# Re-timed second phase: a third feature buffer, paired early output tiles, and reordered q, layernorm and G-copy work across all engines

A Trainium2 kernel in raw Bass, reviewed for correctness before it was run.

## The reference

~~~python
import numpy as np
import jax
import jax.numpy as jnp
def _softmax(x, axis=-1):
    return jax.nn.softmax(x, axis=axis)
def _gelu(x):
    return jax.nn.gelu(x, approximate=True)
def _silu(x):
    return jax.nn.silu(x)
def _sigmoid(x):
    return jax.nn.sigmoid(x)
def _layernorm(x, axis=-1, eps=1e-05):
    m = jnp.mean(x, axis=axis, keepdims=True)
    v = jnp.var(x, axis=axis, keepdims=True)
    return (x - m) / jnp.sqrt(v + eps)
def _scatter_add(tgt, idx, src, axis=0):
    return tgt.at[idx].add(src)
def _segment_sum(src, seg, n):
    return jax.ops.segment_sum(src, seg, n)
kernel_name = 'mk_seq_preln_d1_jaxref_r4_2c2511'
def setup_inputs(seed: int=0):
    np.random.seed(seed)
    _w = jnp.asarray
    def _L0_attn_setup():
        import jax, jax.numpy as jnp
        import numpy as np
        B, N, D = (4, 1024, 256)
        H, DH = (16, 64)
        EPS = 1e-06
        key = jax.random.key(seed)
        ks = jax.random.split(key, 6)
        s = 1.0 / np.sqrt(D)
        return {'x': jax.random.normal(ks[0], (B, N, D), dtype=jnp.float32), 'Wq': jax.random.normal(ks[1], (D, H * DH), dtype=jnp.float32) * s, 'Wk': jax.random.normal(ks[2], (D, H * DH), dtype=jnp.float32) * s, 'Wv': jax.random.normal(ks[3], (D, H * DH), dtype=jnp.float32) * s, 'Wo': jax.random.normal(ks[4], (H * DH, D), dtype=jnp.float32) * s, 'bo': jnp.zeros((D,), dtype=jnp.float32)}
    _L0_attn_in = _L0_attn_setup()
    def _L0_ffn_setup():
        import jax, jax.numpy as jnp
        import numpy as np
        import math
        BETA = 0.9
        THRESHOLD = 1.0
        NUM_STEPS = 5
        ALPHA = 2.0
        @jax.custom_vjp
        def spike_fn(u):
            return (u > 0).astype(u.dtype)
        def _spike_fwd(u):
            return (spike_fn(u), u)
        def _spike_bwd(u, g):
            s = jnp.pi / 2.0 * ALPHA * u
            return (g * (ALPHA / 2.0) / (1.0 + s * s),)
        spike_fn.defvjp(_spike_fwd, _spike_bwd)
        key = jax.random.key(seed)
        k1, k2, k3 = jax.random.split(key, 3)
        n_embd = 256
        x = jax.random.normal(k1, (4, 512, n_embd), dtype=jnp.float32)
        W_fc = jax.random.normal(k2, (4 * n_embd, n_embd), dtype=jnp.float32) / math.sqrt(n_embd)
        W_proj = jax.random.normal(k3, (n_embd, 4 * n_embd), dtype=jnp.float32) / math.sqrt(4 * n_embd)
        return {'x': x, 'W_fc': W_fc, 'W_proj': W_proj}
    _L0_ffn_in = _L0_ffn_setup()
    _d = {'L0_attn_x': _L0_attn_in['x'], 'L0_attn_Wq': _L0_attn_in['Wq'], 'L0_attn_Wk': _L0_attn_in['Wk'], 'L0_attn_Wv': _L0_attn_in['Wv'], 'L0_attn_Wo': _L0_attn_in['Wo'], 'L0_attn_bo': _L0_attn_in['bo'], 'L0_ffn_W_fc': _L0_ffn_in['W_fc'], 'L0_ffn_W_proj': _L0_ffn_in['W_proj']}
    _x0 = _d['L0_attn_x']
    _d['L0_attn_x'] = jax.random.normal(jax.random.fold_in(jax.random.key(seed), 1), (4, 2048, 256), dtype=_x0.dtype)
    del _x0
    return _d
def reference(L0_attn_x, L0_attn_Wq, L0_attn_Wk, L0_attn_Wv, L0_attn_Wo, L0_attn_bo, L0_ffn_W_fc, L0_ffn_W_proj):
    def _L0_attn_ref(x, Wq, Wk, Wv, Wo, bo):
        import jax, jax.numpy as jnp
        import numpy as np
        B, N, D = (4, 1024, 256)
        H, DH = (16, 64)
        EPS = 1e-06
        def split_heads(t):
            b, n, _ = t.shape
            return t.reshape(b, n, H, DH).transpose(0, 2, 1, 3)
        q = split_heads(x @ Wq)
        k = split_heads(x @ Wk)
        v = split_heads(x @ Wv)
        q = jax.nn.elu(q) + 1.0
        k = jax.nn.elu(k) + 1.0
        k_sum = k.sum(axis=2)
        z = jnp.einsum('bhnd,bhd->bhn', q, k_sum)[..., None] + EPS
        kv = jnp.einsum('bhnd,bhne->bhde', k, v)
        out = jnp.einsum('bhnd,bhde->bhne', q, kv) / z
        out = out.transpose(0, 2, 1, 3).reshape(x.shape[0], x.shape[1], H * DH)
        return out @ Wo + bo
    def _L0_ffn_ref(x, W_fc, W_proj):
        import jax, jax.numpy as jnp
        import numpy as np
        import math
        BETA = 0.9
        THRESHOLD = 1.0
        NUM_STEPS = 5
        ALPHA = 2.0
        @jax.custom_vjp
        def spike_fn(u):
            return (u > 0).astype(u.dtype)
        def _spike_fwd(u):
            return (spike_fn(u), u)
        def _spike_bwd(u, g):
            s = jnp.pi / 2.0 * ALPHA * u
            return (g * (ALPHA / 2.0) / (1.0 + s * s),)
        spike_fn.defvjp(_spike_fwd, _spike_bwd)
        h = jnp.square(jax.nn.relu(jnp.einsum('bsd,fd->bsf', x, W_fc)))
        y = jnp.einsum('bsf,df->bsd', h, W_proj)
        def step(mem, _):
            reset = jax.lax.stop_gradient(spike_fn(mem - THRESHOLD))
            mem_new = BETA * mem + y - reset * THRESHOLD
            spk = spike_fn(mem_new - THRESHOLD)
            return (mem_new, spk)
        mem0 = jnp.zeros_like(y)
        _, spks = jax.lax.scan(step, mem0, None, length=NUM_STEPS)
        return jnp.sum(spks, axis=0) / NUM_STEPS
    x = L0_attn_x
    x = x + _L0_attn_ref(_layernorm(x, axis=-1), L0_attn_Wq, L0_attn_Wk, L0_attn_Wv, L0_attn_Wo, L0_attn_bo)
    x = x + _L0_ffn_ref(_layernorm(x, axis=-1), L0_ffn_W_fc, L0_ffn_W_proj)
    return x
_drawn_inputs = setup_inputs
def setup_inputs(seed=0):
    import zlib
    import numpy as np
    out = dict(_drawn_inputs(seed))
    spreads = {'L0_attn_bo': (0.0, 0.1)}
    factors = {'L0_attn_Wq': 3.478}
    for name, (base, spread) in spreads.items():
        noise = np.random.default_rng([zlib.crc32(name.encode()), seed]).standard_normal(out[name].shape)
        drawn = base * np.exp(spread * noise) if base else spread * noise
        out[name] = jnp.asarray(drawn.astype(out[name].dtype))
    for name, factor in factors.items():
        out[name] = (out[name] * factor).astype(out[name].dtype)
    return out
~~~

## The kernel before

This version passed the check below.

Parts that the change does not touch are left out, as marked.

~~~python
from contextlib import ExitStack
import concourse.bass as bass
import numpy as np
from concourse import mybir
ACT = mybir.ActivationFunctionType
ALU = mybir.AluOpType
AX = mybir.AxisListType
F32 = mybir.dt.float32
F16 = mybir.dt.float16
P = 128
HI, LO = 0, 1
PRODUCTS = ((HI, HI), (HI, LO), (LO, HI))
LN_EPS = 1e-5
EXP_LN_SET = 6
Z_EPS = 1e-6
QK_SCALE = 16.0
FC_SCALE = 16.0
PROJ_SCALE = 256.0
QN_SCALE = 256.0
M_SCALE = 64.0
def spike_thresholds(beta=0.9, threshold=1.0, steps=5):
    f = np.float32
# ... lines 23 to 43 left out
def build(nc, x_in, Wq_in, Wk_in, Wv_in, Wo_in, bo_in, Wfc_in, Wproj_in, out):
    B, N, D = x_in.shape
    HD = Wq_in.shape[1]
    F = Wfc_in.shape[0]
    DH = 64
    H = HD // DH
    C2 = D // P
    PAIRS = HD // P
    FB = F // P
    TILES = B * N // P
    BT = TILES // B
    CHUNKS = TILES // 4
    HALF = 512
    assert (D, HD, F, N) == (256, 1024, 1024, 2048)
    THRESHOLDS = spike_thresholds()
    x_rows = x_in.rearrange("b n d -> (b n) d")
    out_rows = out.rearrange("b n d -> (b n) d")
    xT_spill = nc.dram_tensor("xT_spill", [TILES * P, 2 * D], F16).ap()
    ks_rows = nc.dram_tensor("ks_rows", [B, HD], F32).ap()
    ctx = ExitStack()
    with ctx:
        def sb(name, shape, dt):
            return ctx.enter_context(nc.sbuf_tensor(name, shape, dt))
        def sem(name):
            return ctx.enter_context(nc.semaphore(name))
# ... lines 69 to 82 left out
        x2 = sb("x2", [P, 16 * D], F32)
        wo = x2[:, 8 * D:8 * D + PAIRS * D].rearrange("p (j n) -> p j n", j=PAIRS)
        wv = sb("wv", [P, C2, HD], F32)
        xn2T = sb("xn2T", [P, 2, 2 * C2, HALF], F16)
        wk = xn2T[:, :, :, :].rearrange("p a b c -> p (a b c)").rearrange("p (h c n) -> p h c n", h=2, c=C2)
        h_f = sb("h_f", [P, 4, HALF], F32)
        kvT = h_f[:, 0:2, :]
        q_early_even = h_f[:, 2:4, :].rearrange("p a b -> p (a b)")
        h_r = sb("h_r", [P, 2, HALF], F32)
        q_early_odd = h_r[:, :, :].rearrange("p a b -> p (a b)")
        q16_early = gT[:, B - 1, :, :].rearrange("p c n -> p (c n)").bitcast(F16).rearrange(
            "p (s h n) -> p s h n", s=2, h=2)
        qT_early = m_all[:, (B - 1) * 2 * PAIRS * D:].rearrange("p (s k n) -> p s k n", s=2, n=P)
        feat = sb("feat", [P, 2, HD], F32)
        feat16 = sb("feat16", [P, 2, 2, HD], F16)
        xnat = sb("xnat", [P, 4, 2, D], F16)
        xT = sb("xT", [P, 4, 2 * C2, P], F16)
        x_t = sb("x_t", [P, 4, D], F32)
        xn = sb("xn", [P, 2, D], F32)
        out_t = sb("out_t", [P, 4, D], F32)
        spikes = sb("spikes", [P, D], F32)
        xT_early = spikes[:, :].bitcast(F16).rearrange("p (a n) -> p a n", n=P)
        bo_all = sb("bo_all", [P, D], F32)
# ... lines 106 to 120 left out
        proj = ctx.enter_context(nc.psum_tensor("proj", [P, 2, HD], F32))
        acc = ctx.enter_context(nc.psum_tensor("acc", [P, 4, HALF], F32))
# ... lines 123 to 164 left out
        block = ctx.enter_context(nc.Block())
        def live(n):
            return 0 <= n < TILES
        def rows(n):
            return slice(n * P, (n + 1) * P)
        def x2_at(n):
            return x2[:, n % 16 * D:(n % 16 + 1) * D]
        def m_at(b, part, j):
            o = b * (2 * PAIRS * D) + (part * PAIRS + j) * D
            return m_all[:, o:o + D]
        def ks_at(b):
            return ks_all[:, b * HD:(b + 1) * HD]
        def k_feat(n):
            return feat[:, n % 4, :] if n % 4 < 2 else x2[:, (n % 4 - 2) * HD:(n % 4 - 1) * HD]
        EARLY = 4
        def q_feat(n):
            if n < EARLY:
                return q_early_odd if n % 2 else q_early_even
            return feat[:, n % 2, :]
        def q_half(n, part):
            return q16_early[:, n % 2, part, :] if n < EARLY else feat16[:, n % 2, part, :]
        def q_both(n):
            halves = q16_early[:, n % 2, :, :] if n < EARLY else feat16[:, n % 2, :, :]
            return halves.rearrange("p h n -> p (h n)")
        def qT_at(n):
            return qT_early[:, n, :, :] if n < 2 else qT[:, n % 4, :, :]
        def y_at(n):
            return acc[:, 1 - (n % 2 if n >= TILES - 8 else 0), 0:D]
        M_JOBS = 2
        def in_order(b):
            return [("kv", b, 0)] + [("m", b, i) for i in range(M_JOBS)]
        JOBS = [job for b in range(B) for job in in_order(b)]
        GUESTS = {20: ("kv", 0, 0), 22: ("m", 0, 0), 24: ("m", 0, 1), 27: ("q", 0), 33: ("q", 1),
                  36: ("kv", 1, 0), 38: ("m", 1, 0), 40: ("m", 1, 1), 44: ("q", 2), 49: ("q", 3),
                  52: ("kv", 2, 0), 54: ("m", 2, 0), 56: ("m", 2, 1)}
        Q_GUESTS = {guest[1]: n for n, guest in GUESTS.items() if guest[0] == "q"}
        def q_guest(n, after):
            return next((tile for tile, at in Q_GUESTS.items() if at + after == n), None)
        USERS = [("k", 0)]
# ... lines 204 to 208 left out
        USERS += [("q", n) for n in range(EARLY, TILES)]
        def slot(*user):
            return USERS.index(user) % 2
        def through(*job):
            return JOBS.index(job) + 1
        def wait_slot(eng, *user):
            i = USERS.index(user)
            if i >= 2:
                kind, *which = USERS[i - 2]
                if kind == "k":
                    eng.wait_ge(k_elu, which[0] + 1)
                elif kind == "q":
                    eng.wait_ge(q_elu, which[0] + 1)
                else:
                    eng.wait_ge(chain_free, through(kind, *which))
                    if kind == "kv":
                        eng.wait_ge(ks_taken, which[0] + 1)
        def kv_bank(b):
            return acc[:, 1, :] if b == B - 1 else proj[:, slot("kv", b, 0), 0:HALF]
        def ks_bank(b):
            return (acc[:, 3, :] if b == B - 1 else proj[:, slot("kv", b, 0), HALF:])[:, 0:PAIRS * 32]
        def m_half(b, i, side, qq):
            bank = acc[:, 2 + side, :] if b == B - 1 else proj[:, slot("m", b, i), side * HALF:(side + 1) * HALF]
            return bank[:, qq * D:(qq + 1) * D]
        def o_step(n):
            return {0: 3, 1: 4, 2: 5, 3: 5}.get(n, n + 3)
        def f1_step(n):
            return n + 7 if n < 4 else n + 9
        def f2_step(n):
            return n + 11 if n < 4 else n + 13
        def at(step_of, t):
            return [n for n in range(TILES) if step_of(n) == t]
        STEPS = range(3, TILES + 16)
        def flat(w, part):
            return w[:, part, :, :].rearrange("p c n -> p (c n)")
        SPLIT = {"k": (QK_SCALE, 3, [flat(wk, part) for part in (HI, LO)]),
                 "fc": (FC_SCALE, 0, [wnat[:, 0, part, :] for part in (HI, LO)]),
                 "proj": (PROJ_SCALE, 1, [wnat[:, 1, part, :] for part in (HI, LO)]),
                 "q": (QK_SCALE, 2, [flat(wq, part) for part in (HI, LO)])}
        PIECES = [("k", i) for i in (0, 2, 1, 3)] + [(w, i) for w in ("fc", "proj", "q") for i in range(4)]
        SPLIT_AT = {n: PIECES[4 + i] for i, n in enumerate((5, 6, 7, 8, 9, 10, 11, 12, 13, 14, 15, 18))}
# ... lines 250 to 254 left out
        def _(sp):
            def load_x(n, loaded):
                sp.dma_start(x_t[:, n % 4, :], x_rows[rows(n), :]).then_inc(loaded[n % 4], 16)
            def load_piece(w, i):
# ... lines 259 to 270 left out
                else:
                    dst = stage[:, SPLIT[w][1], i * HALF:(i + 1) * HALF]
                    if w == "fc":
                        dst = dst.rearrange("p (f d) -> p f d", f=2)
                sp.dma_start(dst, src).then_inc(wk_loaded[i] if w == "k" else w_loaded[w], 16)
            def turn_xn(n):
                sp.wait_ge(ln1.lo, n + 1)
# ... lines 278 to 288 left out
            def turn_weight(w, part, i, dst):
                if part == HI and i == 0:
                    sp.wait_ge(w_split, 8 + 4 * w)
                sp.dma_start_transpose(dst[:, part, 4 * i:4 * i + 4, :], wnat[:, w, part, i * HALF:(i + 1) * HALF]
                                       ).then_inc(w_turned[2 * w + part], 16)
            def store_ks(b):
                sp.wait_ge(ks_taken, b + 1)
# ... lines 296 to 299 left out
            def load_ks(b):
                sp.wait_ge(w_turned[b], 64)
                sp.wait_ge(ks_stored[b], 64)
                sp.dma_start(ks_at(b), ks_rows[b, :].partition_broadcast(P)).then_inc(ks_loaded[b], 16)
            def turn_q(n):
                sp.wait_ge(q_lo, n + 1)
                if n >= EARLY + 2:
                    sp.wait_ge(o_done, n - 3)
                sp.dma_start_transpose(qT_at(n), q_both(n)).then_inc(qT_ready[n % 4], 16)
            LOADS = {1: ("fc", "fc"), 2: ("fc", "fc")}
            for i, w in enumerate(("proj", "q", "v", "o")):
# ... lines 311 to 356 left out
            def load_x_b(n):
                wait_past(sp, x2_done, n - 3)
                load_x(n, xb_loaded)
            def turn_xn2(n):
                sp.wait_ge(ln2.lo, n + 1)
                wait_past(sp, f1_done, FB * (n // 4 - 1))
                u = n % 4
# ... lines 364 to 367 left out
                sp.dma_start(out_rows[rows(n), :], out_t[:, n % 4, :]).then_inc(out_stored[n % 4], 16)
            sp.wait_ge(ln1.norm, TILES)
            for n in range(4):
                load_x_b(n)
            for n in range(EARLY, EARLY + 4):
                sp.wait_ge(xnT_spilled[n % 4], 16 * CHUNKS)
                sp.wait_ge(k_proj, TILES - 3 + n - EARLY)
                load_xT(n)
            for t in STEPS:
                for n in at(o_step, t - 2):
                    turn_xn2(n)
                if t > 3 and live(t + 4):
                    load_xT(t + 4)
                if t > 3 and live(t):
                    load_x_b(t)
                for n in at(f2_step, t - 2):
                    store_out(n)
                if t - 1 >= EARLY and live(t - 1):
                    if t - 1 == EARLY:
                        sp.wait_ge(ks_full, B)
                    turn_q(t - 1)
                if t == 6:
                    store_ks(B - 1)
                if t == 20:
                    load_ks(B - 1)
            for u in range(4):
                sp.wait_ge(out_stored[u], 16 * CHUNKS)
        @block.tensor
        def _(pe):
            def project(slot, xT_tile, w, split=False):
                for half in range(2):
                    n = 0
# ... lines 400 to 407 left out
                return mm
            def q_tile(n):
                if n < EARLY:
                    pe.wait_ge(xT_early_loaded, 16 * (n + 1))
# ... lines 412 to 414 left out
                wait_slot(pe, "q", n)
                project(slot("q", n), xT_early if n < EARLY else xT[:, n % 4, :, :], wq).then_inc(q_proj, 1)
            def k_tile(n):
                pe.wait_ge(xnT_ready[n % 4], 16 * (n // 4 + 1))
                wait_slot(pe, "k", n)
                project(slot("k", n), xT[:, n % 4, :, :], wk, split=(n == 0)).then_inc(k_proj, 1)
            def g_tile(n):
                b, first = n // BT, n % BT == 0
                pe.wait_ge(k_lo, n + 1)
                for c2 in range(C2):
                    for half in range(2):
                        if first:
                            wait_past(pe, g_copied[c2], 2 * (b - 1) + half + 1)
                        for i, (left, right) in enumerate(PRODUCTS):
                            mm = pe.matmul(acc[:, c2 * 2 + half, :], xnat[:, n % 4, left, c2 * P:(c2 + 1) * P],
                                           feat16[:, n % 2, right, half * HALF:(half + 1) * HALF],
                                           start=(first and i == 0), stop=True, skip_group_check=True)
                mm.then_inc(g_done, 1)
            def ks_job(b):
                pe.wait_ge(k_added, BT * (b + 1))
                groups = kacc[:, b % 2, :].rearrange("p (j a r) -> p a j r", a=4, r=32)
                for a in range(4):
                    mm = pe.matmul(ks_bank(b)[32 * a:32 * a + 32, :], ones[:, 0:32], groups[:, a],
                                   start=True, stop=True)
                mm.then_inc(ks_full, 1)
            def kv_job(b):
                for slot in range(PAIRS):
                    for c2 in range(C2):
                        for side in range(2):
                            head = 4 * (slot % 4) + 2 * side + slot // 4
                            cols = slice(head * DH, (head + 1) * DH)
                            mm = pe.matmul(kv_bank(b)[side * DH:(side + 1) * DH, slot * DH:(slot + 1) * DH],
                                           wv[:, c2, cols], gT[:, b, c2, cols], start=(c2 == 0), stop=(c2 == C2 - 1))
                mm.then_inc(chain_full, 1)
            def m_job(b, i):
                pe.wait_ge(chain_free, through("kv", b, 0))
                for qq in range(2):
                    for s in range(2):
                        for side in range(2):
                            slot = 4 * s + 2 * i + qq
                            own = slice(side * DH, (side + 1) * DH)
                            mm = pe.matmul(m_half(b, i, side, qq)[s * DH:(s + 1) * DH, :],
                                           kvT[own, b % 2, slot * DH:(slot + 1) * DH], wo[own, slot, :],
                                           start=True, stop=True)
                mm.then_inc(chain_full, 1)
            def guest_job(kind, *which):
                if kind == "q":
# ... lines 462 to 479 left out
            for n in range(TILES):
                if live(n + 1):
                    k_tile(n + 1)
                if n in GUESTS and n % BT == 1:
                    guest_job(*GUESTS[n])
                if n == TILES - 1:
                    q_tile(EARLY)
                if n:
                    g_tile(n - 1)
                if n in GUESTS and n % BT != 1:
                    guest_job(*GUESTS[n])
            q_tile(EARLY + 1)
            g_tile(TILES - 1)
            def o_tile(n):
                pe.wait_ge(qT_ready[n % 4], 16 * (n // 4 + 1))
                wait_past(pe, x2_done, n)
                i = 0
                for j in range(PAIRS):
                    for left, right in PRODUCTS:
                        i += 1
                        mm = pe.matmul(acc[:, 0, 0:D], qT_at(n)[:, left * PAIRS + j, :], m_at(n // BT, right, j),
                                       start=(i == 1), stop=(i == PAIRS * len(PRODUCTS)))
                mm.then_inc(o_done, 1)
            def f1_block(c, f):
                if f == 0:
                    for u in range(4):
                        pe.wait_ge(xn2T_ready[u], 16 * (c + 1))
                wait_past(pe, h_relu, FB * c + f - 1)
                i = 0
                for c2 in range(C2):
                    for left, right in PRODUCTS:
                        i += 1
                        mm = pe.matmul(acc[:, 2 + f % 2, :], wfcT[:, left, f * C2 + c2, :], xn2T[:, c % 2, right * C2 + c2, :],
                                       start=(i == 1), stop=(i == C2 * len(PRODUCTS)))
                mm.then_inc(f1_done, 1)
            def f1_quarter(n):
                f1_block(n // 4, 2 * (n % 4))
                f1_block(n // 4, 2 * (n % 4) + 1)
            def f2_tile(n):
                c, u = n // 4, n % 4
                one_by_one = n == TILES - 4
                if u == 0:
                    pe.wait_ge(h_lo, FB * (c + 1) - (2 if one_by_one else 0))
                ahead = n > TILES - 8
                wait_past(pe, spike_steps, 5 * (n - ahead))
                i = 0
                for f in range(FB):
                    if one_by_one and f >= FB - 2:
                        pe.wait_ge(h_lo, FB * c + f + 1)
                    for left, right in PRODUCTS:
                        i += 1
                        mm = pe.matmul(y_at(n), h[:, c % 2, left, f, u * P:(u + 1) * P], wpT[:, right, f::FB, :],
                                       start=(i == 1), stop=(i == FB * len(PRODUCTS)))
                mm.then_inc(f2_done, 1)
            for t in STEPS:
                if t == 3:
                    q_tile(EARLY + 2)
                    pe.wait_ge(g_copied[0], 2 * B)
                    pe.wait_ge(chain_free, through("m", 0, M_JOBS - 1))
                    pe.wait_ge(m_hi, PAIRS)
                if t > EARLY + 1 and live(t + 1):
                    q_tile(t + 1)
                quarters, tiles = at(f1_step, t), at(o_step, t)
                if t > f1_step(0):
                    for n in quarters:
                        f1_quarter(n)
                if tiles:
                    o_tile(tiles[0])
                if t == 4:
                    pe.wait_ge(g_copied[1], 2 * B)
                    ks_job(B - 1)
                    kv_job(B - 1)
                if t == 5:
                    m_job(B - 1, 0)
                if t == 6:
                    pe.wait_ge(chain_free, through("m", B - 1, 0))
                    m_job(B - 1, 1)
                if len(tiles) > 1:
                    o_tile(tiles[1])
                if t == f1_step(0):
                    pe.wait_ge(chain_free, len(JOBS))
                    pe.wait_ge(m_hi, B * PAIRS)
                    for i in range(4):
                        pe.wait_ge(w_turned[i], 64)
                    f1_quarter(0)
                for n in at(f2_step, t):
                    if n == TILES - 8:
                        pe.wait_ge(x2_done, TILES)
                    f2_tile(n)
        @block.scalar
        def _(act):
            def seed_rstd(ln, n):
                u = n % 4
                act.wait_ge(ln.stats, n + 1)
# ... lines 574 to 579 left out
            def neg_part(place, dst, neg):
                act.activation(dst, proj[:, place, :], ACT.Relu, scale=-1.0 / QK_SCALE).then_inc(neg, 1)
            def exp_part(dst, neg, exp, count):
                act.wait_ge(neg, count)
# ... lines 584 to 591 left out
            def k_hi_tile(n):
                act.wait_ge(k_elu, n + 1)
                wait_past(act, g_done, n - 1)
                act.activation(feat16[:, n % 2, HI, :], k_feat(n), ACT.Copy).then_inc(k_hi, 1)
            def copy_g(b):
                act.wait_ge(g_done, BT * (b + 1))
                if b == B - 1:
                    for u in range(EARLY):
# ... lines 600 to 625 left out
            k_neg_tile(0)
            def m_hi_job(b, i):
                act.wait_ge(chain_full, through("m", b, i))
                act.wait_ge(rks_ready, b + 1)
                if b == B - 1:
                    act.wait_ge(o_done, 2)
                for side in range(2):
                    for qq in range(2):
                        j = 2 * (2 * i + qq) + side
                        act.activation(m_at(b, HI, j), m_half(b, i, side, qq), ACT.Copy,
                                       scale=rks[:, b, j:j + 1]).then_inc(m_hi, 1)
            def q_exp_tile(n):
                act.wait_ge(q_proj, n + 1)
                wait_past(act, q_lo, n - 1)
                neg_part(slot("q", n), q_feat(n), q_neg)
                exp_part(q_feat(n), q_neg, q_exp, n + 1)
            def q_hi_tile(n):
                act.wait_ge(q_norm, n + 1)
                if live(n - 2):
                    act.wait_ge(qT_ready[(n - 2) % 4], 16 * ((n - 2) // 4 + 1))
                act.activation(q_half(n, HI), q_feat(n), ACT.Copy).then_inc(q_hi, 1)
            for n in range(TILES + 1):
                if n:
                    k_hi_tile(n - 1)
                if 1 < n < TILES and n % BT == 1:
                    copy_g(n // BT - 1)
                if live(n + 2):
                    xn_hi_a(n + 2)
                if live(n) and n - 1 not in GUESTS:
                    k_exp_tile(n)
                kind, *which = GUESTS.get(n - 1, (None,))
                if kind == "q":
                    q_exp_tile(*which)
                elif kind == "m":
                    m_hi_job(*which)
                if live(n + 3):
                    seed_rstd(ln1, n + 3)
                if live(n + 1):
                    k_neg_tile(n + 1)
                    if n in GUESTS:
# ... lines 666 to 668 left out
                if n in SPLIT_AT:
                    split_hi(*SPLIT_AT[n])
            def xn_hi_b(n):
                wait_past(act, xn2T_ready[n % 4], 16 * (n // 4))
                xn_hi(ln2, n)
# ... lines 674 to 688 left out
            act.wait_ge(k_added, TILES - 3)
            q_exp_tile(EARLY)
            act.wait_ge(k_lo, TILES - 2)
            act.wait_ge(k_added, TILES - 2)
            q_exp_tile(EARLY + 1)
            copy_g(B - 1)
            act.wait_ge(k_lo, TILES)
            act.wait_ge(k_added, TILES)
            act.wait_ge(w_split, 16)
            for t in STEPS:
                for n in at(o_step, t - 1):
                    seed_rstd(ln2, n)
                blocks = [2 * n + i for n in at(f1_step, t) for i in range(2)]
                for k in blocks:
                    relu_block(k)
                for k in blocks:
                    square_block(k)
                for k in blocks:
                    h_hi_block(k)
                if t > EARLY and live(t + 1):
                    q_exp_tile(t + 1)
                for n in at(o_step, t - 1):
                    xn_hi_b(n)
                if t in (5, 6):
                    m_hi_job(B - 1, t - 5)
                if t >= EARLY and live(t):
                    q_hi_tile(t)
        @block.vector
        def _(dve):
            def ln_stats(ln, src, n):
                dve.bn_stats(bn6[:, n % 4, :], src).then_inc(ln.bn, 1)
                dve.wait_ge(ln.bn, n + 1)
                dve.bn_aggr(mv[:, n % 4, :], bn6[:, n % 4, :]).then_inc(ln.stats, 1)
            def newton(ln, n):
                u = n % 4
                r0, p, q, r1 = seed[:, u:u + 1], newt[:, u, 0:1], newt[:, u, 1:2], newt[:, u, 2:3]
                dve.wait_ge(ln.seed, n + 1)
                dve.tensor_scalar(p, mv[:, u, 1:2], LN_EPS, r0, ALU.add, ALU.mult).then_inc(ln.newton, 1)
                dve.wait_ge(ln.newton, 3 * n + 1)
                dve.tensor_scalar(q, p, r0, -0.5, ALU.mult, ALU.mult).then_inc(ln.newton, 1)
                dve.wait_ge(ln.newton, 3 * n + 2)
                dve.tensor_scalar(r1, q, 1.5, r0, ALU.add, ALU.mult).then_inc(ln.newton, 1)
            def normalise(ln, src, n):
                u = n % 4
                dve.wait_ge(ln.newton, 3 * n + 3)
                dve.tensor_scalar(xn[:, n % 2, :], src, mv[:, u, 0:1], newt[:, u, 2:3],
                                  ALU.subtract, ALU.mult).then_inc(ln.norm, 1)
            def xn_lo(ln, n):
                dve.wait_ge(ln.hi, n + 1)
                dve.tensor_tensor(xnat[:, n % 4, LO, :], xn[:, n % 2, :], xnat[:, n % 4, HI, :],
# ... lines 739 to 742 left out
            def split_lo(w, i):
                n, src, hi, lo, scale = split_of(w, i)
                dve.wait_ge(w_hi, n + 1)
                dve.scalar_tensor_tensor(out=lo, in0=src, scalar=scale, in1=hi, op0=ALU.mult,
                                         op1=ALU.subtract).then_inc(w_split, 1)
            def copy_g(b):
                dve.wait_ge(g_done, BT * (b + 1))
                if b == B - 1:
                    for u in range(EARLY):
                        dve.wait_ge(qT_ready[u], 16)
                for half in range(2):
                    dve.tensor_copy(gT[:, b, 1, half * HALF:(half + 1) * HALF], acc[:, 2 + half, :]).then_inc(g_copied[1], 1)
            def take_ks(b):
                dve.wait_ge(ks_full, b + 1)
                dve.transpose(kturn[:, :, :], ks_bank(b).rearrange("p (j r) -> p j r", r=32)
# ... lines 758 to 770 left out
            def k_elu_tile(n):
                dve.wait_ge(k_exp, n + 1)
                elu_plus_one(slot("k", n), k_feat(n)).then_inc(k_elu, 1)
            def k_lo_tile(n):
                dve.wait_ge(k_hi, n + 1)
                dve.tensor_tensor(feat16[:, n % 2, LO, :], k_feat(n), feat16[:, n % 2, HI, :],
                                  ALU.subtract).then_inc(k_lo, 1)
            def take_kv(b):
                dve.wait_ge(chain_full, through("kv", b, 0))
                if b >= 2:
                    dve.wait_ge(chain_full, through("m", b - 2, M_JOBS - 1))
                dve.tensor_copy(kvT[:, b % 2, :], kv_bank(b)).then_inc(chain_free, 1)
            def m_lo_job(b, i):
                dve.wait_ge(chain_full, through("m", b, i))
                dve.wait_ge(rks_ready, b + 1)
                for side in range(2):
                    dve.wait_ge(m_hi, PAIRS * b + 4 * i + 2 * side + 2)
                    for qq in range(2):
                        j = 2 * (2 * i + qq) + side
                        lo = dve.scalar_tensor_tensor(
                            out=m_at(b, LO, j), in0=m_half(b, i, side, qq), scalar=rks[:, b, j:j + 1],
                            in1=m_at(b, HI, j), op0=ALU.mult, op1=ALU.subtract)
                lo.then_inc(chain_free, 1)
            def q_elu_tile(n):
                dve.wait_ge(q_exp, n + 1)
                elu_plus_one(slot("q", n), q_feat(n)).then_inc(q_elu, 1)
            def q_times_ks(n):
                dve.wait_ge(q_elu, n + 1)
                if n % BT == 0:
                    dve.wait_ge(ks_loaded[n // BT], 16)
                dve.tensor_tensor(q_feat(n), q_feat(n), ks_at(n // BT), ALU.mult).then_inc(q_ks, 1)
            def q_reduce(n):
                dve.wait_ge(q_ks, n + 1)
# ... lines 804 to 829 left out
            for n in range(TILES + 1):
# ... lines 831 to 834 left out
                elif kind == "m":
                    m_lo_job(*which)
                elif kind == "q":
                    q_elu_tile(*which)
                if q_guest(n, 5) is not None:
                    q_eps(q_guest(n, 5))
                if live(n + 2):
                    newton(ln1, n + 2)
                if live(n + 3):
                    stats_a(n + 3)
                if q_guest(n, 5) is not None:
                    q_inverse(q_guest(n, 5))
                if 1 < n < TILES and n % BT == 1:
                    copy_g(n // BT - 1)
                if live(n) and n - 1 in GUESTS:
                    k_elu_tile(n)
                if live(n + 2):
                    normalise_a(n + 2)
                if n:
                    k_lo_tile(n - 1)
                if q_guest(n, 3) is not None:
                    q_times_ks(q_guest(n, 3))
                if n - 1 in SPLIT_AT:
                    split_lo(*SPLIT_AT[n - 1])
                if live(n + 2):
                    xn_lo(ln1, n + 2)
                if live(n) and n - 1 not in GUESTS:
                    k_elu_tile(n)
                if q_guest(n, 4) is not None:
                    q_reduce(q_guest(n, 4))
            def spike_step(n, k):
                y = y_at(n)
                level = THRESHOLDS[k] * PROJ_SCALE
                if k == 0:
                    dve.wait_ge(f2_done, n + 1)
                    wait_past(dve, out_ready, n)
                    dve.tensor_scalar(spikes[:, :], y, level, None, ALU.is_gt).then_inc(spike_steps, 1)
                else:
                    dve.wait_ge(spike_steps, 5 * n + k)
                    dve.scalar_tensor_tensor(out=spikes[:, :], in0=y, scalar=level, in1=spikes[:, :],
                                             op0=ALU.is_gt, op1=ALU.add).then_inc(spike_steps, 1)
            def write_out(n):
                dve.wait_ge(spike_steps, 5 * n + 5)
                wait_past(dve, out_stored[n % 4], 16 * (n // 4))
                dve.scalar_tensor_tensor(out=out_t[:, n % 4, :], in0=spikes[:, :], scalar=1.0 / len(THRESHOLDS),
                                         in1=x2_at(n), op0=ALU.mult, op1=ALU.add).then_inc(out_ready, 1)
            def residual(n):
                dve.wait_ge(o_done, n + 1)
                dve.wait_ge(x_biased, n + 1)
                dve.scalar_tensor_tensor(out=x2_at(n), in0=acc[:, 0, 0:D], scalar=1.0 / (QN_SCALE * M_SCALE),
                                         in1=x_t[:, n % 4, :], op0=ALU.mult, op1=ALU.add).then_inc(x2_done, 1)
            def stats_b(n):
                dve.wait_ge(x2_done, n + 1)
                ln_stats(ln2, x2_at(n), n)
            Q_STEPS = (q_elu_tile, q_times_ks, q_reduce, q_eps, q_inverse)
            for step in Q_STEPS:
                step(EARLY)
            q_elu_tile(EARLY + 1)
            copy_g(B - 1)
            dve.wait_ge(k_added, TILES)
            for t in STEPS:
                spiking = at(f2_step, t - 1)
                for k in range(5):
                    if t > EARLY and live(t) and not (k == 0 and t == EARLY + 1):
                        Q_STEPS[k](t)
                    for n in spiking:
                        spike_step(n, k)
                for n in spiking:
                    write_out(n)
                normal, fresh = at(o_step, t - 1), at(o_step, t)
                for n in normal:
                    newton(ln2, n)
                    normalise(ln2, x2_at(n), n)
                for n in fresh[:1]:
                    residual(n)
                for n in normal:
                    xn_lo(ln2, n)
                for n in fresh[:1]:
                    stats_b(n)
                if t == 4:
                    take_ks(B - 1)
                    take_kv(B - 1)
                for n in fresh[1:]:
                    residual(n)
                    stats_b(n)
                if t in (5, 6):
                    m_lo_job(B - 1, t - 5)
        @block.gpsimd
        def _(pool):
            def add_k(n):
                b = n // BT
                pool.wait_ge(k_elu, n + 1)
                if n < TILES - 3:
                    pool.wait_ge(ln1.lo, n + 4)
                else:
                    pool.wait_ge(k_lo, min(n + 2, TILES))
                if n % BT == 0:
                    wait_past(pool, ks_full, b - 1)
                    pool.tensor_copy(kacc[:, b % 2, :], k_feat(n)).then_inc(k_added, 1)
                else:
                    pool.wait_ge(k_added, n)
                    pool.tensor_tensor(kacc[:, b % 2, :], kacc[:, b % 2, :], k_feat(n), ALU.add).then_inc(k_added, 1)
            def normalise_q(n, part=0, parts=1):
                own = slice(part * H // parts, (part + 1) * H // parts)
                heads = q_feat(n).rearrange("p (h d) -> p h d", h=H)[:, own, :]
# ... lines 940 to 942 left out
                if part == parts - 1:
                    done.then_inc(q_norm, 1)
            def q_lo_tile(n, part=0, parts=1):
                own = slice(part * HD // parts, (part + 1) * HD // parts)
                pool.wait_ge(q_hi, n + 1)
                done = pool.tensor_tensor(q_half(n, LO)[:, own], q_feat(n)[:, own], q_half(n, HI)[:, own], ALU.subtract)
                if part == parts - 1:
                    done.then_inc(q_lo, 1)
            for n in range(TILES):
                add_k(n)
                for tile, at_n in Q_GUESTS.items():
                    if n - at_n in (4, 5):
                        normalise_q(tile, n - at_n - 4, 2)
                    if n - at_n in (8, 9, 10, 11):
                        q_lo_tile(tile, n - at_n - 8, 4)
            def bias_x(n):
                pool.wait_ge(xb_loaded[n % 4], 16 * (n // 4 + 1))
                pool.tensor_tensor(x_t[:, n % 4, :], x_t[:, n % 4, :], bo_all[:, :], ALU.add).then_inc(x_biased, 1)
            def h_lo_block(k):
                c, f = k // FB, k % FB
                pool.wait_ge(h_hi, k + 1)
                pool.tensor_tensor(h[:, c % 2, LO, f, :], h_f[:, k % 4, :], h[:, c % 2, HI, f, :],
                                   ALU.subtract).then_inc(h_lo, 1)
            pool.wait_ge(w_loaded["bo"], 16)
            normalise_q(EARLY)
            for n in range(2):
                bias_x(n)
            for t in STEPS:
                if t - 1 >= EARLY and live(t - 1):
                    q_lo_tile(t - 1)
                for n in at(f1_step, t):
                    h_lo_block(2 * n)
                    h_lo_block(2 * n + 1)
                if live(t - 1):
                    bias_x(t - 1)
                if t > EARLY and live(t):
                    normalise_q(t)
_INS = ['L0_attn_x', 'L0_attn_Wq', 'L0_attn_Wk', 'L0_attn_Wv', 'L0_attn_Wo', 'L0_attn_bo', 'L0_ffn_W_fc', 'L0_ffn_W_proj']
def kernel(**inputs):
    import numpy as _np
    import concourse.bacc as _bacc
    from concourse import mybir as _mybir
    from concourse.bass_utils import run_bass_kernel_spmd as _run
    nc = _bacc.Bacc("TRN2", target_bir_lowering=False, num_devices=1)
    arrays, args = {}, []
    for name in _INS:
        a = _np.ascontiguousarray(inputs[name])
        arrays[f"in_{name}_dram"] = a
        args.append(nc.dram_tensor(f"in_{name}_dram", a.shape, _mybir.dt.from_np(a.dtype), kind="ExternalInput").ap())
    shape = arrays["in_L0_attn_x_dram"].shape
    args.append(nc.dram_tensor("out_0_dram", shape, _mybir.dt.float32, kind="ExternalOutput").ap())
# ... lines 994 to 997 left out
~~~

## The change

The change shortens the hand-over from the K/G phase to the output and FFN phase. The first four output tiles run two per step on alternating PSUM banks, the FFN of chunk 0 starts one step earlier, and the last KV product moves to bank 2 so that bank 1 is free. A third `feat` buffer lets q normalisation, the q high and low halves and the q transpose run one step later without stalling the next `q_exp_tile`. The per-batch G copies move behind the k work that the PE waits for.

~~~diff
--- before.py
+++ after.py
@@ -92,9 +92,9 @@
         q_early_odd = h_r[:, :, :].rearrange("p a b -> p (a b)")
         q16_early = gT[:, B - 1, :, :].rearrange("p c n -> p (c n)").bitcast(F16).rearrange(
             "p (s h n) -> p s h n", s=2, h=2)
         qT_early = m_all[:, (B - 1) * 2 * PAIRS * D:].rearrange("p (s k n) -> p s k n", s=2, n=P)
-        feat = sb("feat", [P, 2, HD], F32)
+        feat = sb("feat", [P, 3, HD], F32)
         feat16 = sb("feat16", [P, 2, 2, HD], F16)
         xnat = sb("xnat", [P, 4, 2, D], F16)
         xT = sb("xT", [P, 4, 2 * C2, P], F16)
         x_t = sb("x_t", [P, 4, D], F32)
@@ -174,14 +174,14 @@
             return m_all[:, o:o + D]
         def ks_at(b):
             return ks_all[:, b * HD:(b + 1) * HD]
         def k_feat(n):
-            return feat[:, n % 4, :] if n % 4 < 2 else x2[:, (n % 4 - 2) * HD:(n % 4 - 1) * HD]
+            return feat[:, n % 4, :] if n % 4 < 3 else x2[:, 4 * D:8 * D]
         EARLY = 4
         def q_feat(n):
             if n < EARLY:
                 return q_early_odd if n % 2 else q_early_even
-            return feat[:, n % 2, :]
+            return feat[:, (n - EARLY) % 3, :]
         def q_half(n, part):
             return q16_early[:, n % 2, part, :] if n < EARLY else feat16[:, n % 2, part, :]
         def q_both(n):
             halves = q16_early[:, n % 2, :, :] if n < EARLY else feat16[:, n % 2, :, :]
@@ -223,20 +223,24 @@
                     eng.wait_ge(chain_free, through(kind, *which))
                     if kind == "kv":
                         eng.wait_ge(ks_taken, which[0] + 1)
         def kv_bank(b):
-            return acc[:, 1, :] if b == B - 1 else proj[:, slot("kv", b, 0), 0:HALF]
+            return acc[:, 2, :] if b == B - 1 else proj[:, slot("kv", b, 0), 0:HALF]
         def ks_bank(b):
             return (acc[:, 3, :] if b == B - 1 else proj[:, slot("kv", b, 0), HALF:])[:, 0:PAIRS * 32]
         def m_half(b, i, side, qq):
             bank = acc[:, 2 + side, :] if b == B - 1 else proj[:, slot("m", b, i), side * HALF:(side + 1) * HALF]
             return bank[:, qq * D:(qq + 1) * D]
+        def o_bank(n):
+            return acc[:, n % 2 if n < 4 else 0, 0:D]
         def o_step(n):
-            return {0: 3, 1: 4, 2: 5, 3: 5}.get(n, n + 3)
+            return 3 + n // 2 if n < 4 else n + 3
+        def lo_step(n):
+            return o_step(n) + (1 if n < 4 else 2)
         def f1_step(n):
-            return n + 7 if n < 4 else n + 9
+            return n + 6 if n < 4 else n + 9
         def f2_step(n):
-            return n + 11 if n < 4 else n + 13
+            return n + 10 if n < 4 else n + 13
         def at(step_of, t):
             return [n for n in range(TILES) if step_of(n) == t]
         STEPS = range(3, TILES + 16)
         def flat(w, part):
@@ -373,20 +377,20 @@
                 sp.wait_ge(xnT_spilled[n % 4], 16 * CHUNKS)
                 sp.wait_ge(k_proj, TILES - 3 + n - EARLY)
                 load_xT(n)
             for t in STEPS:
-                for n in at(o_step, t - 2):
+                for n in at(lo_step, t):
                     turn_xn2(n)
                 if t > 3 and live(t + 4):
                     load_xT(t + 4)
                 if t > 3 and live(t):
                     load_x_b(t)
                 for n in at(f2_step, t - 2):
                     store_out(n)
-                if t - 1 >= EARLY and live(t - 1):
-                    if t - 1 == EARLY:
+                if t - 2 >= EARLY and live(t - 2):
+                    if t - 2 == EARLY:
                         sp.wait_ge(ks_full, B)
-                    turn_q(t - 1)
+                    turn_q(t - 2)
                 if t == 6:
                     store_ks(B - 1)
                 if t == 20:
                     load_ks(B - 1)
@@ -491,14 +495,14 @@
             q_tile(EARLY + 1)
             g_tile(TILES - 1)
             def o_tile(n):
                 pe.wait_ge(qT_ready[n % 4], 16 * (n // 4 + 1))
-                wait_past(pe, x2_done, n)
+                wait_past(pe, x2_done, n - 1 if n < 4 else n)
                 i = 0
                 for j in range(PAIRS):
                     for left, right in PRODUCTS:
                         i += 1
-                        mm = pe.matmul(acc[:, 0, 0:D], qT_at(n)[:, left * PAIRS + j, :], m_at(n // BT, right, j),
+                        mm = pe.matmul(o_bank(n), qT_at(n)[:, left * PAIRS + j, :], m_at(n // BT, right, j),
                                        start=(i == 1), stop=(i == PAIRS * len(PRODUCTS)))
                 mm.then_inc(o_done, 1)
             def f1_block(c, f):
                 if f == 0:
@@ -536,33 +540,28 @@
                     q_tile(EARLY + 2)
                     pe.wait_ge(g_copied[0], 2 * B)
                     pe.wait_ge(chain_free, through("m", 0, M_JOBS - 1))
                     pe.wait_ge(m_hi, PAIRS)
-                if t > EARLY + 1 and live(t + 1):
+                if t == 5:
+                    m_job(B - 1, 0)
+                    q_tile(EARLY + 3)
+                if t > 6 and live(t + 1):
                     q_tile(t + 1)
-                quarters, tiles = at(f1_step, t), at(o_step, t)
-                if t > f1_step(0):
-                    for n in quarters:
-                        f1_quarter(n)
-                if tiles:
-                    o_tile(tiles[0])
+                if t == 6:
+                    pe.wait_ge(chain_free, through("m", B - 1, 0))
+                    m_job(B - 1, 1)
+                    pe.wait_ge(chain_free, len(JOBS))
+                    pe.wait_ge(m_hi, B * PAIRS)
+                    for i in range(4):
+                        pe.wait_ge(w_turned[i], 64)
+                for n in at(f1_step, t):
+                    f1_quarter(n)
+                for n in at(o_step, t):
+                    o_tile(n)
                 if t == 4:
                     pe.wait_ge(g_copied[1], 2 * B)
                     ks_job(B - 1)
                     kv_job(B - 1)
-                if t == 5:
-                    m_job(B - 1, 0)
-                if t == 6:
-                    pe.wait_ge(chain_free, through("m", B - 1, 0))
-                    m_job(B - 1, 1)
-                if len(tiles) > 1:
-                    o_tile(tiles[1])
-                if t == f1_step(0):
-                    pe.wait_ge(chain_free, len(JOBS))
-                    pe.wait_ge(m_hi, B * PAIRS)
-                    for i in range(4):
-                        pe.wait_ge(w_turned[i], 64)
-                    f1_quarter(0)
                 for n in at(f2_step, t):
                     if n == TILES - 8:
                         pe.wait_ge(x2_done, TILES)
                     f2_tile(n)
@@ -635,9 +634,9 @@
                         act.activation(m_at(b, HI, j), m_half(b, i, side, qq), ACT.Copy,
                                        scale=rks[:, b, j:j + 1]).then_inc(m_hi, 1)
             def q_exp_tile(n):
                 act.wait_ge(q_proj, n + 1)
-                wait_past(act, q_lo, n - 1)
+                wait_past(act, q_lo, n - 1 if n < EARLY else n - 2)
                 neg_part(slot("q", n), q_feat(n), q_neg)
                 exp_part(q_feat(n), q_neg, q_exp, n + 1)
             def q_hi_tile(n):
                 act.wait_ge(q_norm, n + 1)
@@ -646,14 +645,14 @@
                 act.activation(q_half(n, HI), q_feat(n), ACT.Copy).then_inc(q_hi, 1)
             for n in range(TILES + 1):
                 if n:
                     k_hi_tile(n - 1)
-                if 1 < n < TILES and n % BT == 1:
-                    copy_g(n // BT - 1)
                 if live(n + 2):
                     xn_hi_a(n + 2)
                 if live(n) and n - 1 not in GUESTS:
                     k_exp_tile(n)
+                if 1 < n < TILES and n % BT == 1:
+                    copy_g(n // BT - 1)
                 kind, *which = GUESTS.get(n - 1, (None,))
                 if kind == "q":
                     q_exp_tile(*which)
                 elif kind == "m":
@@ -697,23 +696,27 @@
             act.wait_ge(w_split, 16)
             for t in STEPS:
                 for n in at(o_step, t - 1):
                     seed_rstd(ln2, n)
+                if t < 7:
+                    for n in at(o_step, t - 1):
+                        xn_hi_b(n)
+                if t in (5, 6):
+                    m_hi_job(B - 1, t - 5)
+                if t > EARLY and live(t + 1):
+                    q_exp_tile(t + 1)
                 blocks = [2 * n + i for n in at(f1_step, t) for i in range(2)]
                 for k in blocks:
                     relu_block(k)
                 for k in blocks:
                     square_block(k)
                 for k in blocks:
                     h_hi_block(k)
-                if t > EARLY and live(t + 1):
-                    q_exp_tile(t + 1)
-                for n in at(o_step, t - 1):
-                    xn_hi_b(n)
-                if t in (5, 6):
-                    m_hi_job(B - 1, t - 5)
-                if t >= EARLY and live(t):
-                    q_hi_tile(t)
+                if t > EARLY and live(t - 1):
+                    q_hi_tile(t - 1)
+                if t >= 7:
+                    for n in at(o_step, t - 1):
+                        xn_hi_b(n)
         @block.vector
         def _(dve):
             def ln_stats(ln, src, n):
                 dve.bn_stats(bn6[:, n % 4, :], src).then_inc(ln.bn, 1)
@@ -843,10 +846,8 @@
                 if live(n + 3):
                     stats_a(n + 3)
                 if q_guest(n, 5) is not None:
                     q_inverse(q_guest(n, 5))
-                if 1 < n < TILES and n % BT == 1:
-                    copy_g(n // BT - 1)
                 if live(n) and n - 1 in GUESTS:
                     k_elu_tile(n)
                 if live(n + 2):
                     normalise_a(n + 2)
@@ -859,8 +860,10 @@
                 if live(n + 2):
                     xn_lo(ln1, n + 2)
                 if live(n) and n - 1 not in GUESTS:
                     k_elu_tile(n)
+                if 1 < n < TILES and n % BT == 1:
+                    copy_g(n // BT - 1)
                 if q_guest(n, 4) is not None:
                     q_reduce(q_guest(n, 4))
             def spike_step(n, k):
                 y = y_at(n)
@@ -892,34 +895,40 @@
             q_elu_tile(EARLY + 1)
             copy_g(B - 1)
             dve.wait_ge(k_added, TILES)
             for t in STEPS:
-                spiking = at(f2_step, t - 1)
+                normal, fresh, spiking = at(o_step, t - 1), at(o_step, t), at(f2_step, t - 1)
+                if t < 7:
+                    for n in normal:
+                        newton(ln2, n)
+                        normalise(ln2, x2_at(n), n)
+                    for n in fresh:
+                        residual(n)
+                        stats_b(n)
+                    for n in normal:
+                        xn_lo(ln2, n)
+                    if t == 4:
+                        take_ks(B - 1)
+                        take_kv(B - 1)
+                    if t in (5, 6):
+                        m_lo_job(B - 1, t - 5)
+                else:
+                    for n in at(lo_step, t):
+                        xn_lo(ln2, n)
                 for k in range(5):
                     if t > EARLY and live(t) and not (k == 0 and t == EARLY + 1):
                         Q_STEPS[k](t)
                     for n in spiking:
                         spike_step(n, k)
                 for n in spiking:
                     write_out(n)
-                normal, fresh = at(o_step, t - 1), at(o_step, t)
-                for n in normal:
-                    newton(ln2, n)
-                    normalise(ln2, x2_at(n), n)
-                for n in fresh[:1]:
-                    residual(n)
-                for n in normal:
-                    xn_lo(ln2, n)
-                for n in fresh[:1]:
-                    stats_b(n)
-                if t == 4:
-                    take_ks(B - 1)
-                    take_kv(B - 1)
-                for n in fresh[1:]:
-                    residual(n)
-                    stats_b(n)
-                if t in (5, 6):
-                    m_lo_job(B - 1, t - 5)
+                if t >= 7:
+                    for n in normal:
+                        newton(ln2, n)
+                        normalise(ln2, x2_at(n), n)
+                    for n in fresh:
+                        residual(n)
+                        stats_b(n)
         @block.gpsimd
         def _(pool):
             def add_k(n):
                 b = n // BT
@@ -963,21 +972,20 @@
                 pool.wait_ge(h_hi, k + 1)
                 pool.tensor_tensor(h[:, c % 2, LO, f, :], h_f[:, k % 4, :], h[:, c % 2, HI, f, :],
                                    ALU.subtract).then_inc(h_lo, 1)
             pool.wait_ge(w_loaded["bo"], 16)
-            normalise_q(EARLY)
-            for n in range(2):
+            for n in range(4):
                 bias_x(n)
             for t in STEPS:
-                if t - 1 >= EARLY and live(t - 1):
-                    q_lo_tile(t - 1)
+                if t - 2 >= EARLY and live(t - 2):
+                    q_lo_tile(t - 2)
+                if t > EARLY and live(t - 1):
+                    normalise_q(t - 1)
+                if t >= EARLY and live(t):
+                    bias_x(t)
                 for n in at(f1_step, t):
                     h_lo_block(2 * n)
                     h_lo_block(2 * n + 1)
-                if live(t - 1):
-                    bias_x(t - 1)
-                if t > EARLY and live(t):
-                    normalise_q(t)
 _INS = ['L0_attn_x', 'L0_attn_Wq', 'L0_attn_Wk', 'L0_attn_Wv', 'L0_attn_Wo', 'L0_attn_bo', 'L0_ffn_W_fc', 'L0_ffn_W_proj']
 def kernel(**inputs):
     import numpy as _np
     import concourse.bacc as _bacc
~~~

## The check

The check is the build for the chip, then a run in the instruction-level simulator with its race detector on. The run must end, and the outputs must be finite and agree with the reference within bounds. The ways it can end:

A. it passes
B. a data race: two accesses to the same memory (SBUF, PSUM or DRAM) that nothing orders, a PSUM bank conflict among them
C. a semaphore race: a wait that different increments can meet, or an increment or clear that is not ordered with a wait and can change what the wait sees
D. deadlock or hang: instructions wait on each other for ever, whether the build finds the cycle, the simulator stops, or the run times out
E. NaN or inf turns up in an output or on the way
F. wrong values: finite, but they differ from the reference by more than the check allows
G. a read of memory that was never written or still holds another tile's data, or an access out of bounds
H. the build refuses the kernel: no space, an operand or instruction that the hardware rules do not allow, or a check of the builder such as low-precision accumulation
I. the chip stops the program with an error

## The review, before the run

Sizes used: TILES=64, BT=16, FB=8, EARLY=4.

**Feature slots.** `q_feat(n)` is now `feat[:, (n - EARLY) % 3, :]`, so tile n overwrites tile n-3. Its last reader is `q_lo_tile(n-3)`, and `q_exp_tile` waits for q_lo ≥ n-2, which is exactly that tile.
- At the hand-over, q4 and q5 replace k60 and k61 behind the existing k_lo and k_added waits.
- q6 takes `feat[2]` from k62 after k_lo ≥ 64 and k_added ≥ 64.
- k63 sits in `x2[:, 4*D:8*D]`, first overwritten by `residual(4)`. DVE waited k_added ≥ 64 before the loop. Safe.

**PSUM.**
- `o_tile(0)` and `o_tile(1)` use banks 0 and 1 after g_copied[0] ≥ 8.
- `o_tile(2)` waits x2_done ≥ 1, `o_tile(3)` waits ≥ 2 and `o_tile(4)` waits ≥ 4. Each bank has been read before it is rewritten.
- `y_at` first uses bank 1 at t=10, after the PE has passed x2_done ≥ 4.
- `kv_job(3)` in bank 2 follows g_copied[1] ≥ 8. `m_job(3,0)` overwrites banks 2 and 3 only after chain_free from `take_kv`, which follows `take_ks` on DVE.
- `f1_quarter(0)`, now at t=6, follows chain_free = len(JOBS) and m_hi ≥ 32.

**Aliases.**
- `relu_block` and `square_block` at t=6 overwrite h_r and kvT. They consume f1 results issued after `m_job(3,1)`, and `q_exp_tile(6)` already required q_lo ≥ 4, so the early q buffers are dead.
- `turn_q(4)` keeps the ks_full ≥ 4 wait at its new step.
- feat16 is guarded because `q_hi_tile(n)` waits for the transpose of tile n-2.

**Counts.**
- q_tile: 6 at t=3, 7 at t=5, then 8 to 63 from t=7.
- normalise_q and q_hi: 4 to 63 at t=5 to 64. q_lo and turn_q: t=6 to 65. `o_tile(63)` is at t=66.
- bias_x: 0 to 3 first, then t. xn_lo: 0 to 3 in the t<7 branch, then n at n+5, matching `turn_xn2`.
- The last store is at t=78, inside STEPS.

**Deadlock.**
- ACT step 6 needs q_proj ≥ 8 before the FFN blocks. `q_tile(7)` was moved to PE t=5, ahead of the t=6 waits.
- `m_hi_job(3,1)` precedes that work on ACT, and `m_lo_job(3,1)` comes first on DVE at t=6, so the PE's chain_free wait is met.
- In steady state, ACT's `q_exp_tile(t+1)` needs Pool's first operation of step t, which needs ACT's `q_hi_tile(t-2)` from step t-1. No cycle.
- The moved `copy_g` waits only for g_done of the finished batch. At n=33 the q1 guest needs k_elu ≥ 34, now produced before the copy.

**Layernorm buffers.** `normalise(n)` reuses `xn[:, n % 2]` after `xn_lo(n-2)`: it waits for `ln.newton` ≥ 3n+3, an increment of a DVE instruction issued after `xn_lo(n-2)`, and `xn_lo` waits for the ACT read.

**Space.** `feat` grows by 4 KiB. The visible tensors come to about 84 KiB. The large shared ones, inferred from their indexing, come to about 120 KiB. With a few small tiles the total is near 206 KiB. The Trainium skill's SBUF page gives about 208 KiB usable. Tight, but it appears to fit.

**Least trusted place.** The small reciprocal buffer between `q_inverse` and `normalise_q` has its depth in lines left out.
- Previously, q_exp(n)'s wait for q_lo(n-2) also proved `normalise_q(n-2)` done, enough for two slots. Now it proves only `normalise_q(n-3)`.
- From n=9, `xn_lo(ln2, n-5)` restores the order, because its high half follows `q_hi_tile(n-2)` on ACT. At n=6, `m_lo_job(3,1)` does the same.
- At n=7 and n=8 nothing visible orders DVE's `q_reduce` or `q_inverse` behind Pool's `normalise_q(5)` or `normalise_q(6)`.
- Two slots with no q_norm wait would be a race. Four slots, as for the layernorm statistics, or an explicit wait, are safe.

Arithmetic and scales are unchanged, so wrong values are unlikely without a race.

Chances: A 65%, B 18%, C 2%, D 5%, E 1%, F 2%, G 1%, H 5%, I 1%.

Forecast: A

## The result

The version failed with a data race.

~~~text
PsumBankConflict: PSUM bank conflict (core 0): DVE READ(acc) and the earlier PE WRITE(acc) both use PSUM bank 4, partitions 0-31, and nothing orders them: the earlier instruction is PE instruction #1864 and engine DVE is only synchronized with PE instructions through #1860. Two engines may not access one 2048-byte PSUM bank within the same 32-partition quadrant at the same time, reads included and whether or not their bytes overlap (here partitions 0-127 on PE and 0-127 on DVE): the bank is one single-ported RAM per partition and the hardware does not arbitrate. On trn2 the NEFF runs to completion and NRT reports TRAINIUM_NC_ERROR_TYPE_PSUM_COLLISION (NRT_EXEC_COMPLETED_WITH_ERR, code 1004), a colliding read can return corrupted data and a colliding Activation or DVE write is mostly dropped; measured for every pairing of a PE write, an Activation read or write and a DVE read or write in one block, clean across quadrants and across banks. Order the two with a semaphore wait, or put them on different banks. (neuron-cc's scheduler fences such pairs, in a pass concourse does not run; Tile serializes the accesses to each PSUM bank.)
Prior Instruction I-3524 :  PE Matmult out=[dt.float32@acc_set:[[2048, 128], [1, 256]]] in=[dt.float16@m_all_set+256:[[16384, 128], [1, 256]], dt.float16@qT_set+4224:[[8192, 128], [1, 128]]] start_tensor_calc=False stop_tensor_calc=False tile_size=(128, 128) tile_position=(0, 0) 
Current Instruction I-13110 : DVE TensorScalarPtr wait:S[x_biased]>=2 out=[dt.float32@x2_set+256:[[4096, 128], [1, 256]]] in=[dt.float32@acc_set:[[2048, 128], [1, 256]], 0.00006103515625, dt.float32@x_t_set+256:[[1024, 128], [1, 256]]] op0=AluOpType.mult reverse0=False op1=AluOpType.add reverse1=False apply_transpose=False is_tensor_scalar_addr=False is_scalar_tensor_tensor=True is_tensor_tensor_scan=False negate_second_output=False  update:S[x2_done]++1
~~~

## The repair

A later version passed the same check. Against the failing version:

~~~diff
--- before.py
+++ after.py
@@ -878,19 +878,19 @@
                                              op0=ALU.is_gt, op1=ALU.add).then_inc(spike_steps, 1)
             def write_out(n):
                 dve.wait_ge(spike_steps, 5 * n + 5)
                 wait_past(dve, out_stored[n % 4], 16 * (n // 4))
                 dve.scalar_tensor_tensor(out=out_t[:, n % 4, :], in0=spikes[:, :], scalar=1.0 / len(THRESHOLDS),
                                          in1=x2_at(n), op0=ALU.mult, op1=ALU.add).then_inc(out_ready, 1)
             def residual(n):
                 dve.wait_ge(o_done, n + 1)
                 dve.wait_ge(x_biased, n + 1)
-                dve.scalar_tensor_tensor(out=x2_at(n), in0=acc[:, 0, 0:D], scalar=1.0 / (QN_SCALE * M_SCALE),
+                dve.scalar_tensor_tensor(out=x2_at(n), in0=o_bank(n), scalar=1.0 / (QN_SCALE * M_SCALE),
                                          in1=x_t[:, n % 4, :], op0=ALU.mult, op1=ALU.add).then_inc(x2_done, 1)
             def stats_b(n):
                 dve.wait_ge(x2_done, n + 1)
                 ln_stats(ln2, x2_at(n), n)
             Q_STEPS = (q_elu_tile, q_times_ks, q_reduce, q_eps, q_inverse)
             for step in Q_STEPS:
                 step(EARLY)
             q_elu_tile(EARLY + 1)
             copy_g(B - 1)
~~~

## Why

The change adds `o_bank(n)`, which returns `acc[:, n % 2 if n < 4 else 0, 0:D]`, and makes `o_tile` write there. So tiles 0 and 2 land in bank 0 of `acc`, and tiles 1 and 3 in bank 1. It also loosens the PE wait to `wait_past(pe, x2_done, n - 1 if n < 4 else n)`, which is right only if each reader also alternates.

The reader was not changed. `residual(n)` still has `in0=acc[:, 0, 0:D]` for every n.

**The message, worked out**
- DVE instruction: it writes `x2_set+256`, which is `x2_at(1)` since D is 256. It waits for `S[x_biased]>=2` and reads `acc_set` at offset 0. This is `residual(1)` on bank 0 of `acc`.
- PE instruction: it writes `acc_set` at offset 0 and reads `qT_set+4224`. A `qT` slot holds 16 × 128 = 2048 elements, so 4224 = 2 × 2048 + 128, which is slot 2, block 1. The other operand, `m_all_set+256`, is `m_at(0, HI, 1)`. This is `o_tile(2)` at j = 1 with the (HI, HI) product, its fourth matmul.
- `proj` covers four 2 KiB banks per partition, so bank 0 of `acc` fits the tool's PSUM bank 4.

**The order of events**
1. At t = 3 the PE issues `o_tile(0)` and `o_tile(1)`. At t = 4 it reaches `o_tile(2)`.
2. Besides `qT_ready`, `o_tile(2)` waits on `x2_done` for one residual, so it may start once `residual(0)` has finished.
3. `residual(1)` waits `o_done` ≥ 2, which covers the PE only through `o_tile(1)`. The distance from #1860 to #1864 fits four matmuls.
4. So `residual(1)` reads bank 0 while `o_tile(2)` may be writing it, and no semaphore orders the two.

There is a value fault as well. Tile 1's product is in bank 1, so `residual(1)` would add tile 0's product or tile 2's partial or complete sums. `residual(3)` would take tile 2's result from bank 0, although `o_tile(4)` waits for `x2_done` ≥ 4 and does not race with it. The tool stopped at the bank conflict first.

**The repair**
It changes one line: `in0=o_bank(n)`. Now `residual(1)` reads bank 1, whose next output tile, `o_tile(3)`, waits for `x2_done` ≥ 2, that is, for `residual(1)`. `residual(2)` on bank 0 is followed there by `o_tile(4)`, which waits for 4. The loosened wait becomes correct, and each residual receives its own tile. This cures the fault and does not merely quiet the checker, and the repaired version passed.

The third `feat` slot, the moved `copy_g`, the later `turn_q`, the FFN steps and the move of `kv_bank` to bank 2 stayed as they were through the repair, so they did not cause this failure.

The run does not show how wrong the values would have been, since it ended at the conflict.

## On a chip

Yes: the Trainium skill's page "PSUM — Partial Sum Buffer" says a TensorE write and a VectorE read on one bank and quadrant at once are not arbitrated, end the run with status 1004 and can return wrong data. Whether the two would overlap in time on a given run is not shown. By the code, tiles 1 and 3 would be wrong even without a collision, because their residuals read the bank that does not hold their product.

## The review in hindsight

The step that went wrong is "`o_tile(2)` waits x2_done ≥ 1, `o_tile(3)` waits ≥ 2 and `o_tile(4)` waits ≥ 4. Each bank has been read before it is rewritten." It counts the waits correctly but takes it for granted that `residual(n)` reads `o_bank(n)`. The review names `residual(4)` for what it overwrites, but nowhere states which bank `residual` reads.

That body was printed in full and is absent from the diff: `in0=acc[:, 0, 0:D]`. Set beside `o_bank(1)`, which is bank 1, it shows at once that tile 1's reader looks at bank 0. With x2_done ≥ 1, `o_tile(2)` is free to rewrite that bank before `residual(1)` has run.

"Arithmetic and scales are unchanged, so wrong values are unlikely without a race" rests on the same unchecked assumption, since the residuals of tiles 1 and 3 take the wrong bank whatever the timing.

The place the review trusted least, where it named a possible race, was the reciprocal buffer between `q_inverse` and `normalise_q`. That is a different place, and the passing repair left it untouched.

## What to carry to other kernels

When a change moves a producer to another PSUM bank or makes it alternate, list every reader of the old address, including those outside the diff, and check that each uses the same index function. A wait loosened on the strength of double-buffering is sound only if the consumer alternates too. Counting semaphore values is not enough: for each wait, write down which bank the instruction that signals it actually reads.
